# A change to a kernel

A Trainium2 kernel in raw Bass. Each change is traced through the code before it is run; then its result is given, and at the end why.

## The inputs

From the reference program:

~~~python
kernel_name = 'mk_xattn_ffn_d1_seqx_r4_51f25f'
~~~

The reference program's inputs, by name, type and shape:

~~~text
x: float32 [4, 512, 512]
itok_BxS_13_99985: int32 [4, 512]
ctx_2048: float32 [4, 512, 512]
L0_ffn_router_w: float32 [8, 512]
L0_ffn_wg: float32 [8, 512, 512]
L0_ffn_wu: float32 [8, 512, 512]
L0_ffn_wd: float32 [8, 512, 512]
~~~

## The kernel

This version passes the check below. Parts that the changes do not touch are left out, as marked.

~~~python
from contextlib import ExitStack
import concourse.bass as bass
from concourse import mybir
ALU = mybir.AluOpType
ACT = mybir.ActivationFunctionType
X = mybir.AxisListType.X
F32 = mybir.dt.float32
F32R = mybir.dt.float32r
BF16 = mybir.dt.bfloat16
F16 = mybir.dt.float16
I8 = mybir.dt.int8
I16 = mybir.dt.int16
I32 = mybir.dt.int32
U32 = mybir.dt.uint32
P = 128
N = 2048
D = 512
K = D // P
TILES = N // P
E1, E2 = 4, 8
B1 = TILES + E1 - 1
B2 = TILES + E2 - 1
MATS = 3 * E2
ID_STEP = 25000 // E1
EPS = 1e-5
QMAX = 127.0
CAP = N + P
FILLER_BLOCK = E2 * CAP
SCRATCH_ROWS = FILLER_BLOCK + P
ROW = D + 8
RSTD, INV, SCALE, NEG, TOKEN, CUBE, RATIO = range(D, D + 7)
BEYOND = 1.0e9
MASKED = 1 << 20
EARLY, EARLY_AFTER = 5, 14
FULL = 9
RUNS = 2 * E2 + 1
DVE_COLS = 512
RING, ROWS = 5, 3
WARM_UP = (9, 3)
TICKS, STEPS = B1 + 1, B2 + 5
GROUPS = [range(0, 3), range(3, EARLY), range(EARLY, FULL), range(9, 11), range(11, 15), range(15, 19), range(19, B2)]
EXTRA = (21, 22)
ORDER = [m for m in range(MATS) if m not in EXTRA]
ABOVE = 2
assert len(ORDER) == TICKS + ABOVE
X_MATRIX = 19
X_USERS = range(RING - 1, B1, RING)
SUM_PIECES = 4
EXTRA_CUTS = (0, 704, 1376, 2048)
SCALE_PIECES = len(EXTRA_CUTS) - 1
FIRST_PIECE = (3, 11)
EXTRA_SUMS = {FIRST_PIECE[i] + j: (i, j) for i in range(2) for j in range(SUM_PIECES)}
EXTRA_TOTAL = {FIRST_PIECE[i] + SUM_PIECES: i for i in range(2)}
EXTRA_MEAN = {FIRST_PIECE[i] + SUM_PIECES + 1: i for i in range(2)}
EXTRA_SCALES = {FIRST_PIECE[i] + SUM_PIECES + 1 + j: (i, j) for i in range(2) for j in range(SCALE_PIECES)}
EXTRA_CUT = {FIRST_PIECE[i] + SUM_PIECES + 1 + SCALE_PIECES: i for i in range(2)}
def moe_program(nc, x_in, tokens_in, ctx_in, router_in, weights_in, out):
    with ExitStack() as whole:
        stack = [whole]
        def sb(name, shape, dt):
            return stack[-1].enter_context(nc.sbuf_tensor(name, shape, dt))
        def sem(name):
            return whole.enter_context(nc.semaphore(name))
        x1_rows = nc.dram_tensor("x1_rows", [SCRATCH_ROWS, ROW], F32).ap()
        bank = [whole.enter_context(nc.psum_tensor(f"bank{i}", [P, D], F32)) for i in range(8)]
# ... lines 66 to 78 left out
        before = sb("before", [P, P], F32)
# ... lines 80 to 95 left out
        earlier = sb("earlier", [P, E1 * TILES], F32)
# ... lines 97 to 168 left out
        def spare(matrix, n, dt):
            first = matrix * K * D
            return ternary[:, first:first + n].bitcast(dt)
# ... lines 172 to 179 left out
        def staged_of(i):
            return staged_early[i - 2] if i in (2, 3) else staged[i % 2][:, :]
# ... lines 182 to 201 left out
        def pairs(transposed):
            return transposed.bitcast(I8)
        def side(halves, k):
            return halves.rearrange("p (c t two) -> p c two t", two=2, t=P)[:, k // 2, k % 2, :]
        def down_bank(b):
            return {B2 - 2: u_ps[1], B2 - 1: g_ps[1]}.get(b, d_ps[b % 2])
# ... lines 208 to 241 left out
        slots_ready, experts2_ready, blocks_ready = (sem(n) for n in ("slots_ready", "experts2_ready", "blocks_ready"))
        spread_ready, by_slot_ready = sem("spread_ready"), sem("by_slot_ready")
        x1_in = [sem(f"x1_in{s}") for s in range(B2)]
        first_sizes, sizes = sem("first_sizes"), sem("sizes")
        t8_ready, tT_ready, qT_ready = (sem(n) for n in ("t8_ready", "tT_ready", "qT_ready"))
        g_ready, u_ready, relu_ready, relu2_ready = (sem(n) for n in ("g_ready", "u_ready", "relu_ready", "relu2_ready"))
# ... lines 248 to 251 left out
        HOT_TILES = [(0, 6), (6, 12), (12, TILES)]
        def landed(b):
            return 16 * (b // ROWS + 1)
        def group_of(s):
            return next(i for i, slots in enumerate(GROUPS) if s in slots)
        def sizes_of(group):
            early = group_of(EARLY) - 1
            return 3 * min(group, early) + 6 * max(group - early, 0)
        def norm2_at(b):
            return 7 * min(b, EARLY_AFTER + 1) + 5 * max(b - EARLY_AFTER - 1, 0)
# ... lines 262 to 266 left out
            def load_context(e):
                sp.dma_start(ctx_raw[e], ctx_in[e]).then_inc(ctx_in_sem[e], 16)
# ... lines 269 to 300 left out
            def load(s):
                first = sp.value_load(base[s >= EARLY][s:s + 1, 0:1], min_val=0, max_val=SCRATCH_ROWS - P)
                sp.dma_start(cols_of([s], 0, ROW), x1_rows[bass.ds(first, P)]).then_inc(x1_in[s], 16)
# ... lines 304 to 367 left out
            def high_halves(e):
                pool.wait_ge(ctx_lo_ready, e)
                pool.wait_ge(ctx_in_sem[e], 16)
                pool.tensor_copy(ctx_hi[:, e * K * D:(e + 1) * K * D], ctx_raw[e]).then_inc(pool_hi_ready, 1)
            def inverse_deviation(b):
                if not 0 <= b < B1:
                    return
                if b >= 2:
                    pool.wait_ge(p_ready, b - 1)
                pool.wait_ge(var_ready, b + 1)
                pool.tensor_tensor(rstd1[b % 2][:, :], var_eps[b % 2][:, :], half_powers[:, 0:1], ALU.pow)\
                    .then_inc(rstd1_ready, 1)
            def quantising(b):
                deviation_of(b)
                steps_of(b)
            def deviation_of(b):
                if not 0 <= b < B1:
                    return
                s, r = ln2[b % 2], row[b % ROWS]
                pool.wait_ge(squares_ready, b + 1)
                pool.tensor_scalar(s[:, 2:3], s[:, 1:2], 1e-10 / D, 1e-10 * EPS, ALU.mult, ALU.add).then_inc(norm2, 1)
                pool.tensor_copy(r[:, TOKEN:TOKEN + 1].bitcast(I32), gather1[:, b:b + 1]).then_inc(norm2, 1)
            def steps_of(b):
                roots_of(b)
                scale_of(b)
                ratio_of(b)
                cube_of(b)
            def roots_of(b):
                if not 0 <= b < B1:
                    return
                s, r = ln2[b % 2], row[b % ROWS]
                pool.wait_ge(norm2, norm2_at(b) + 1)
                pool.wait_ge(largest_ready, b + 1)
                pool.tensor_tensor(r[:, RSTD:INV + 1], s[:, 2:4], half_powers[:, :], ALU.pow).then_inc(norm2, 1)
            def scale_of(b):
                if not 0 <= b < B1:
                    return
                r = row[b % ROWS]
                pool.wait_ge(norm2, norm2_at(b) + 3)
                pool.tensor_scalar(r[:, SCALE:SCALE + 1], r[:, INV:INV + 1], r[:, RSTD:RSTD + 1], QMAX,
                                   ALU.min, ALU.mult).then_inc(norm2, 1)
            def ratio_of(b):
                if not 0 <= b < B1:
                    return
                s, r = ln2[b % 2], row[b % ROWS]
                pool.wait_ge(norm2, norm2_at(b) + 3)
                pool.tensor_scalar(r[:, RATIO:RATIO + 1], r[:, INV:INV + 1], s[:, 3:4], r[:, RSTD:RSTD + 1],
                                   ALU.mult, ALU.mult).then_inc(norm2, 1)
# ... lines 416 to 424 left out
            def place(b):
                if not 0 <= b < B1:
                    return
                if b >= ROWS:
                    pool.wait_ge(row_out[b % ROWS], landed(b - ROWS))
                pool.wait_ge(index_ready, b + 1)
                pool.tensor_scalar(store_at[b % ROWS][:, :], index_f[b % 2][:, :], pad1[:, b:b + 1], None, ALU.add)\
                    .then_inc(store_at_ready, 1)
            def store(b):
                if not 0 <= b < B1:
                    return
                pool.wait_ge(store_at_ready, b + 1)
                pool.wait_ge(norm2, norm2_at(b + 1))
                pool.indirect_dma_start(x1_rows, bass.IndirectOffsetOnAxis(ap=store_at[b % ROWS][:, :], axis=0),
                                        row[b % ROWS][:, :], None, bounds_check=last_place, oob_is_err=False)\
                    .then_inc(row_out[b % ROWS], 16)
# ... lines 441 to 497 left out
            def output_scale(b):
                if group_of(b) == 0:
                    pool.wait_ge(first_sizes, 3)
                else:
                    pool.wait_ge(sizes, sizes_of(group_of(b)))
                pool.wait_ge(amax_ready, b + 1)
                pool.tensor_scalar(out_scale[:, b:b + 1], fac[b % 2][:, 0:1], least_max[:, b:b + 1],
                                   down_size[:, b:b + 1], ALU.max, ALU.mult).then_inc(out_scale_ready, 1)
# ... lines 506 to 539 left out
        def _(act):
            act.preload_act_table(ACT.Silu)
            def high_halves(e):
                act.wait_ge(ctx_in_sem[e], 16)
                nc.scalar.activation(ctx_hi[:, e * K * D:(e + 1) * K * D], ctx_raw[e], ACT.Copy)\
                    .then_inc(ctx_hi_ready, 1)
# ... lines 546 to 559 left out
            def scale_part(i):
                m = ORDER[i]
                act.wait_ge(w_scale_ready, i + 1)
                nc.scalar.activation(ternary[:, m * K * D + DVE_COLS:(m + 1) * K * D].bitcast(I16),
                                     staged_of(i)[:, DVE_COLS:], ACT.Copy, scale=w_scale[:, m:m + 1])\
                    .then_inc(act_part, 1)
            def sum_piece(x, j):
                n = K * D // SUM_PIECES
                act.wait_ge(extra_in, 16 * (x + 1))
                if x or j:
                    act.wait_ge(extra_abs_ready, SUM_PIECES * x + j)
                nc.scalar.activation(dump[:, :], extra[:, j * n:(j + 1) * n], ACT.Abs,
                                     accum_out=extra_sum[:, SUM_PIECES * x + j:SUM_PIECES * x + j + 1])\
                    .then_inc(extra_abs_ready, 1)
# ... lines 574 to 577 left out
                    act.wait_ge(extra_abs_ready, SUM_PIECES * (x + 1))
                else:
                    act.wait_ge(extra_part, SCALE_PIECES * x + j)
                nc.scalar.activation(ternary[:, m * K * D + first:m * K * D + end].bitcast(I16),
                                     extra[:, first:end], ACT.Copy, scale=w_scale[:, m:m + 1])\
                    .then_inc(extra_part, 1)
            def evict_pT(b):
                if not 0 <= b < B1:
                    return
                act.wait_ge(pT_ready, b + 1)
                nc.scalar.activation(pT_hi[:, :], pT_ps[:, :], ACT.Copy).then_inc(pT_hi_ready, 1)
            def square(b):
                if not 0 <= b < B1:
                    return
                act.wait_ge(mean2_ready, b + 1)
                if b >= 1:
                    act.wait_ge(largest_ready, b)
                nc.scalar.activation(squares[:, :], row[b % ROWS][:, 0:D], ACT.Square,
                                     bias=row[b % ROWS][:, NEG:NEG + 1],
                                     accum_out=ln2[b % 2][:, 1:2]).then_inc(squares_ready, 1)
            def silu(b):
                if not 0 <= b < B1:
                    return
                act.wait_ge(a_ready, b + 1)
                act.wait_ge(rstd1_ready, b + 1)
                if b >= 1:
                    act.wait_ge(pT_ready, b)
                nc.scalar.activation(p[:, :], a_ps[b % 2][:, :], ACT.Silu, scale=rstd1[b % 2][:, :])\
                    .then_inc(sil_ready, 1)
            def evict_x1T(b):
                if not 0 <= b < B1:
                    return
                act.wait_ge(x1T_ready, b + 1)
                if b >= 1:
                    act.wait_ge(logits_ready, b)
                nc.scalar.activation(x1T[:, :], x1T_ps[:, :], ACT.Copy).then_inc(x1T_copied, 1)
            def evict_hT(b):
                if not 0 <= b < B1:
                    return
                act.wait_ge(hT_ready, b + 1)
                if b >= 1:
                    act.wait_ge(a_ready, b)
                nc.scalar.activation(hT_hi[:, :], hT_ps[:, :], ACT.Copy).then_inc(hT_hi_ready, 1)
            def evict_tT(b):
                if not 0 <= b < B2:
                    return
                act.wait_ge(tT_ready, b + 1)
                if b >= 2:
                    act.wait_ge(u_ready, b - 1)
                else:
                    act.wait_ge(a_ready, B1)
                nc.scalar.activation(qT[b % 2][:, :], pairs(tT_ps), ACT.Copy).then_inc(qT_ready, 1)
            def relu_of(b):
                if not 0 <= b < B2:
                    return
                act.wait_ge(g_ready, b + 1)
                if b >= 1:
                    act.wait_ge(relu2_ready, b)
                nc.scalar.activation(relu[:, :], g_ps[b % 2][:, :], ACT.Relu).then_inc(relu_ready, 1)
            def square_of(b):
                if not 0 <= b < B2:
                    return
                act.wait_ge(relu_ready, b + 1)
                if b >= 1:
                    act.wait_ge(prod_ready, b)
                nc.scalar.activation(relu2[:, :], relu[:, :], ACT.Square).then_inc(relu2_ready, 1)
            def evict_rT(b):
                if not 0 <= b < B2:
                    return
                act.wait_ge(rT_ps_ready, b + 1)
                if b >= 2:
                    act.wait_ge(d_ready, b - 1)
                nc.scalar.activation(rT[b % 2][:, :], pairs(rT_ps), ACT.Copy).then_inc(rT_ready, 1)
            def quantise_last(half):
                cols = slice(half * D // 2, (half + 1) * D // 2)
                if half == 0:
                    act.wait_ge(r_scale_ready, B2)
                    act.wait_ge(rT_ps_ready, B2 - 1)
                nc.scalar.activation(r8[:, cols], prod[(B2 - 1) % 2][:, cols], ACT.Copy,
                                     scale=fac[(B2 - 1) % 2][:, 2:3]).then_inc(r8_ready, 1)
            def evict_last(half):
                act.wait_ge(rT_ps_ready, B2 + half)
                if half == 0:
                    act.wait_ge(d_ready, B2 - 2)
                nc.scalar.activation(rT[(B2 - 1) % 2][:, half * D // 2:(half + 1) * D // 2],
                                     pairs(last_ps[half]), ACT.Copy).then_inc(rT_ready, 1)
            def copy_by_slot(late):
                act.wait_ge(blocks_ready, late + 1)
                nc.scalar.activation(by_slot[late][:, :], by_slot_ps[late], ACT.Copy).then_inc(by_slot_ready, 1)
            def quantise_prod(b):
                if not 0 <= b < B2:
                    return
                act.wait_ge(r_scale_ready, b + 1)
                if b >= 1:
                    act.wait_ge(rT_ps_ready, b)
                nc.scalar.activation(r8[:, :], prod[b % 2][:, :], ACT.Copy, scale=fac[b % 2][:, 2:3])\
                    .then_inc(r8_ready, 1)
            high_halves(0)
            sum_abs(0)
            high_halves(1)
            sum_abs(1)
            evict_hT(0)
            scale_part(0)
            scale_part(1)
            silu(0)
            evict_hT(1)
            evict_pT(0)
            sum_abs(2)
            silu(1)
            evict_hT(2)
            scale_part(2)
            sum_abs(3)
            for t in range(2, TICKS):
                evict_pT(t - 1)
                if t == 2:
                    sum_abs(2 + ABOVE)
                square(t - 2)
                silu(t)
                evict_x1T(t - 2)
                evict_hT(t + 1)
                if t == 2:
                    scale_part(3)
                if t < B1:
                    scale_part(t + ABOVE)
                if t in EXTRA_SCALES:
                    scale_piece(*EXTRA_SCALES[t])
                if t != B1 - 1:
                    sum_abs(min(t, B1 - 1) + 1 + ABOVE)
                if t in EXTRA_SUMS:
                    sum_piece(*EXTRA_SUMS[t])
            evict_tT(0)
            square(B1 - 1)
            evict_x1T(B1 - 1)
            scale_part(B1 + ABOVE)
            evict_tT(1)
            copy_by_slot(0)
            relu_of(0)
            square_of(0)
            evict_tT(2)
            relu_of(1)
            square_of(1)
            quantise_prod(0)
            evict_tT(3)
            for u in range(2, B2 - 1):
                relu_of(u)
                if u in (3, 4, B2 - 2):
                    evict_tT(u + 1)
                square_of(u)
                if 4 < u < B2 - 2:
                    evict_tT(u + 1)
                if u == 4:
                    copy_by_slot(1)
                evict_rT(u - 2)
                quantise_prod(u - 1)
            relu_of(B2 - 1)
            square_of(B2 - 1)
            quantise_prod(B2 - 2)
            evict_rT(B2 - 3)
            evict_rT(B2 - 2)
            for half in range(2):
                quantise_last(half)
            for half in range(2):
                evict_last(half)
        @block.vector
        def _(dve):
            chain = sem("chain")
            count = [0]
            def link(ins):
                count[0] += 1
                ins.then_inc(chain, 1)
                dve.wait_ge(chain, count[0])
            dve.wait_ge(made, 2)
            dve.tensor_copy(iota[:, :], iota_i[:, :])
            dve.tensor_copy(iota16[:, :], iota_i[:, :]).then_inc(iota_read, 1)
            dve.tensor_copy(token1[:, :], token1_i[:, :])
            dve.memset(at_least[:, 0:TILES], 1.0)
            link(dve.memset(at_least[:, E1 * TILES:], 0.0))
            dve.wait_ge(token_in, 16)
            wide = [P, E1 - 1, TILES]
            link(dve.scalar_tensor_tensor(at_least[:, TILES:E1 * TILES].rearrange("p (e t) -> p e t", t=TILES),
                                          iota[:, 1:E1, None].to_broadcast(wide), float(ID_STEP),
                                          token_ids[:, None, :].to_broadcast(wide), ALU.mult, ALU.is_le))
            link(dve.tensor_tensor(member[:, :], at_least[:, 0:E1 * TILES], at_least[:, TILES:], ALU.subtract))
            m3 = member[:, :].rearrange("p (e t) -> p e t", e=E1)
            blocks, blocks_sum, excess, excess_sum, start, lift, per_expert = (small[:, i, :] for i in range(7))
            blocks = blocks.bitcast(I32)
            count_ps = bank[5][:, 0:E1]
            dve.tensor_reduce(per_expert, m3, X, ALU.add).then_inc(counting, 1)
            dve.wait_ge(made, 3)
            link(dve.tensor_tensor_scan(scan[:, :], ones_wide, member[:, :], 0.0, ALU.mult, ALU.add))
            link(dve.tensor_tensor(earlier[:, :], scan[:, :], member[:, :], ALU.subtract))
            dve.sem_inc(sorting, 1)
            dve.wait_ge(sort_pe, 1)
            link(dve.tensor_scalar(blocks, count_ps, 1.0 / P, 0.5 - 0.5 / P, ALU.max, ALU.add))
            link(dve.tensor_tensor(excess, blocks, count_ps, ALU.subtract))
            link(dve.tensor_tensor_scan(excess_sum, ones[:, 0:E1], excess, 0.0, ALU.mult, ALU.add))
            link(dve.tensor_tensor(lift, excess_sum, excess, ALU.subtract))
            wide = [P, E1, TILES]
            dve.wait_ge(sort_pe, 2)
            rank3 = bank[7][:, 0:E1 * TILES].rearrange("p (e t) -> p e t", e=E1)
            placed3 = placed[:, :].rearrange("p (e t) -> p e t", e=E1)
            link(dve.scalar_tensor_tensor(placed3, small[:, 5, :, None].to_broadcast(wide), float(P), rank3,
                                          ALU.mult, ALU.add))
            link(dve.tensor_tensor(placed3, placed3, m3, ALU.mult))
            link(dve.tensor_reduce(place[:, :], placed[:, :].rearrange("p (e t) -> p t e", e=E1), X, ALU.add))
            link(dve.tensor_scalar(place_block[:, :], place[:, :], 1.0 / P, 0.5 / P - 0.5, ALU.mult, ALU.add))
            dve.scalar_tensor_tensor(place_row[:, :], place_block[:, :], -float(P), place[:, :], ALU.mult, ALU.add)\
                .then_inc(placing, 1)
            wide = [P, TILES, B1]
            link(dve.tensor_tensor(block_hot, iota[:, None, 0:B1].to_broadcast(wide),
                                   place_block[:, :, None].to_broadcast(wide), ALU.is_equal))
            dve.tensor_tensor(block_hot, block_hot, token1[:, :, None].to_broadcast(wide), ALU.mult)\
                .then_inc(blocks_hot_ready, 1)
            dve.wait_ge(placing, 1)
            for first, end in HOT_TILES:
                wide = [P, end - first, P]
                dve.tensor_tensor(row_hot[:, first:end, :], iota16[:, None, :].to_broadcast(wide),
                                  place_row[:, first:end, None].to_broadcast(wide), ALU.is_equal).then_inc(hot_ready, 1)
            link(dve.tensor_tensor_scan(blocks_sum, ones[:, 0:E1], blocks, 0.0, ALU.mult, ALU.add))
            link(dve.tensor_tensor(start, blocks_sum, blocks, ALU.subtract))
            dve.wait_ge(router_landed, 16)
            dve.tensor_reduce(router_sum[:, :], router[:, :].rearrange("p (k e) -> p e k", k=K), X,
                              ALU.add).then_inc(router_sum_ready, 1)
            table_ps = bank[6][:, 0:B1]
            dve.wait_ge(sort_pe, 3)
            dve.tensor_scalar(gather1[:, :], table_ps, -1.0, 0.0, ALU.add, ALU.max).then_inc(sorted1, 1)
            wide = [P, B1, E1 - 1]
            started13 = started1[:, :].rearrange("p (b e) -> p b e", b=B1)
            link(dve.tensor_tensor(started13, iota[:, 0:B1, None].to_broadcast(wide),
                                   small[:, 4:5, 1:].to_broadcast(wide), ALU.is_ge))
            link(dve.tensor_reduce(expert1_f[:, :], started13, X, ALU.add))
            dve.tensor_copy(expert1[:, :], expert1_f[:, :]).then_inc(experts1_ready, 1)
            dve.tensor_scalar(pad1[:, :], table_ps, 0.0, BEYOND, ALU.is_equal, ALU.mult).then_inc(tables1_ready, 1)
            dve.tensor_scalar(valid[:, :], table_ps, 0.0, None, ALU.is_gt).then_inc(table_read, 1)
            dve.wait_ge(made, 8)
            dve.tensor_copy(ident16[:, :], ident[:, :])
            dve.tensor_copy(before16[:, :], before[:, :])
            dve.tensor_scalar(expert_block[:, :], iota[:, 0:E2], float(CAP // P), 1.0, ALU.mult, ALU.add)
            dve.tensor_copy(early_reached[:, E2 + 1:], token1[:, 0:1])
            dve.tensor_copy(late_reached[:, RUNS + 1:], token1[:, 0:1])
            dve.tensor_copy(ones16[:, :], ones[:, :])
            dve.tensor_scalar(from16[:, :], before[:, :], -1.0, 1.0, ALU.mult, ALU.add)
            dve.tensor_scalar(ebase16[:, :], iota[:, 0:E2], float(CAP // P), 1.0, ALU.mult,
                              ALU.add).then_inc(consts_ready, 1)
            router3 = router[:, :].rearrange("p (k e) -> p k e", k=K)
            dve.wait_ge(router_mean_ready, 1)
            link(dve.tensor_scalar(router_sum[:, :], router_ps, 1.0 / D, None, ALU.mult))
            dve.tensor_tensor(router3, router3, router_sum[:, None, :].to_broadcast([P, K, E2]),
                              ALU.subtract).then_inc(centred, 1)
            def low_half(e, part):
                first = part * K * D // 2
                cols = slice(e * K * D + first, e * K * D + first + K * D // 2)
                if part == 0:
                    dve.wait_ge(*((ctx_hi_ready, e + 1) if e < 2 else (pool_hi_ready, e - 1)))
                ins = dve.tensor_tensor(ctx_lo[:, cols], ctx_raw[e][:, first:first + K * D // 2],
                                        ctx_hi[:, cols].bitcast(F32), ALU.subtract)
                if part == 1:
                    ins.then_inc(ctx_lo_ready, 1)
            def mean_of(i):
                m = ORDER[i]
                dve.wait_ge(mean_ready, i + 1)
                dve.tensor_scalar(w_mean[:, m:m + 1], mean_ps[:, 64 + 2 * i:65 + 2 * i], 1.0 / (D * D), EPS,
                                  ALU.mult, ALU.max).then_inc(w_mean_ready, 1)
            def scale_of(i):
                m = ORDER[i]
                dve.wait_ge(w_mean_ready, i + 1)
                dve.reciprocal(w_scale[:, m:m + 1], w_mean[:, m:m + 1]).then_inc(w_scale_ready, 1)
            def scale_part(i):
                m = ORDER[i]
                dve.wait_ge(w_scale_ready, i + 1)
                dve.tensor_scalar(ternary[:, m * K * D:m * K * D + DVE_COLS].bitcast(I16),
                                  staged_of(i)[:, 0:DVE_COLS], w_scale[:, m:m + 1], None, ALU.mult)\
                    .then_inc(dve_part, 1)
            def limit(m):
                cols = slice(m * K * D, (m + 1) * K * D)
                dve.tensor_scalar(ternary[:, cols], ternary[:, cols].bitcast(I16), 1.0, -1.0, ALU.min, ALU.max)\
                    .then_inc(cut_ready, 1)
            def cut(i):
                dve.wait_ge(dve_part, i + 1)
                dve.wait_ge(act_part, i + 1)
                limit(ORDER[i])
            def extra_total(x, i):
                dve.wait_ge(extra_abs_ready, SUM_PIECES * (x + 1))
                dve.tensor_reduce(abs_sum[:, 2 * i + 1:2 * i + 2], extra_sum[:, SUM_PIECES * x:SUM_PIECES * (x + 1)],
                                  X, ALU.add).then_inc(extra_total_ready, 1)
            def extra_mean(x, i):
                m = EXTRA[x]
                dve.tensor_scalar(w_mean[:, m:m + 1], mean_ps[:, 65 + 2 * i:66 + 2 * i], 1.0 / (D * D), EPS,
                                  ALU.mult, ALU.max).then_inc(extra_mean_ready, 1)
            def extra_scale(x):
                m = EXTRA[x]
                dve.wait_ge(extra_mean_ready, x + 1)
                dve.reciprocal(w_scale[:, m:m + 1], w_mean[:, m:m + 1]).then_inc(extra_scale_ready, 1)
            def extra_cut(x):
                dve.wait_ge(extra_part, SCALE_PIECES * (x + 1))
                limit(EXTRA[x])
            def moments_of(b):
                if not 0 <= b < B1:
                    return
                dve.wait_ge(x_in_sem[b % RING], 16 * (b // RING + 1))
                dve.bn_stats(stats[:, :], x[b % RING]).then_inc(stats_ready, 1)
            def aggregate(b):
                if not 0 <= b < B1:
                    return
                dve.wait_ge(stats_ready, b + 1)
                dve.bn_aggr(moments[b % 2][:, :], stats[:, :]).then_inc(moments_ready, 1)
            def variance(b):
                if not 0 <= b < B1:
                    return
                dve.wait_ge(moments_ready, b + 1)
                dve.tensor_scalar(var_eps[b % 2][:, :], moments[b % 2][:, 1:2], EPS, None, ALU.add)\
                    .then_inc(var_ready, 1)
            def normalise(b):
                if not 0 <= b < B1:
                    return
                dve.wait_ge(moments_ready, b + 1)
                if b >= 1:
                    dve.wait_ge(hT_ready, b)
                dve.tensor_scalar(h[:, :], x[b % RING], moments[b % 2][:, 0:1], None, ALU.subtract)\
                    .then_inc(h_ready, 1)
            def hT_rest(b):
                if not 0 <= b < B1:
                    return
                dve.wait_ge(hT_hi_ready, b + 1)
                dve.tensor_tensor(hT_lo[:, :], hT_ps[:, :], hT_hi[:, :].bitcast(F32), ALU.subtract)\
                    .then_inc(hT_lo_ready, 1)
            def gate(b):
                if not 0 <= b < B1:
                    return
                dve.wait_ge(sil_ready, b + 1)
                dve.scalar_tensor_tensor(p[:, :], a_ps[b % 2][:, :], rstd1[b % 2][:, :], p[:, :],
                                         ALU.mult, ALU.mult).then_inc(p_ready, 1)
# ... lines 910 to 927 left out
            def negative_mean(b):
                if not 0 <= b < B1:
                    return
                dve.wait_ge(x1_ready, b + 1)
                dve.tensor_scalar(row[b % ROWS][:, NEG:NEG + 1], ln2[b % 2][:, 0:1], -1.0 / D, None, ALU.mult)\
                    .then_inc(mean2_ready, 1)
            def largest(b):
                if not 0 <= b < B1:
                    return
                dve.wait_ge(squares_ready, b + 1)
                dve.tensor_scalar(squares[:, :], squares[:, :], 0.0, 1e-37, ALU.max, ALU.max,
                                  accum_out=ln2[b % 2][:, 3:4]).then_inc(largest_ready, 1)
            def top_logits(b):
                if not 0 <= b < B1:
                    return
                dve.wait_ge(logits_ready, b + 1)
                dve.max(best[:, :], logits_ps[:, 0:E2]).then_inc(best_ready, 1)
            def choice(b):
                if not 0 <= b < B1:
                    return
                dve.wait_ge(best_ready, b + 1)
                dve.max_index(best_at[:, :], best[:, :], logits_ps[:, 0:E2]).then_inc(choice_ready, 1)
# ... lines 950 to 965 left out
            def next_link(ins):
                count[0] += 1
                ins.then_inc(chain, 1)
            def after_links():
                dve.wait_ge(chain, count[0])
# ... lines 971 to 1056 left out
            def mean_products():
# ... lines 1058 to 1071 left out
                yield from slot_factors(0, E2, range(EARLY))
            def quantise(b):
                if not 0 <= b < B2:
                    return
                dve.wait_ge(x1_in[b], 16)
                if b >= 2:
                    dve.wait_ge(tT_ready, b - 1)
                else:
                    dve.wait_ge(hT_ready, B1)
                dve.tensor_scalar(t8[b % 2][:, :], cols_of([b], 0, D), cols_of([b], NEG), cols_of([b], SCALE),
                                  ALU.add, ALU.mult).then_inc(t8_ready, 1)
            def product_of(b):
                if not 0 <= b < B2:
                    return
                dve.wait_ge(u_ready, b + 1)
                dve.wait_ge(relu2_ready, b + 1)
                if b >= 2:
                    dve.wait_ge(r8_ready, b - 1)
                dve.tensor_tensor(prod[b % 2][:, :], u_ps[b % 2][:, :], relu2[:, :], ALU.mult)\
                    .then_inc(prod_ready, 1)
            def largest_product(b):
                if not 0 <= b < B2:
                    return
                dve.wait_ge(prod_ready, b + 1)
                if b >= 2:
                    dve.wait_ge(out_scale_ready, b - 1)
                f = fac[b % 2]
                dve.tensor_reduce(f[:, 0:1], prod[b % 2][:, :], X, ALU.max,
                                  apply_absolute_value=True).then_inc(amax_ready, 1)
            def product_scale(b):
                inverse_largest(b)
                scale_from(b)
            def inverse_largest(b):
                if not 0 <= b < B2:
                    return
                f = fac[b % 2]
                dve.wait_ge(amax_ready, b + 1)
                dve.reciprocal(f[:, 1:2], f[:, 0:1]).then_inc(inv_ready, 1)
# ... lines 1110 to 1131 left out
            def output(b):
                if not 0 <= b < B2:
                    return
                dve.wait_ge(d_ready, b + 1)
                dve.wait_ge(out_scale_ready, b + 1)
                dve.scalar_tensor_tensor(cols_of([b], 0, D), down_bank(b)[:, :], out_scale[:, b:b + 1],
                                         cols_of([b], 0, D), ALU.mult, ALU.add).then_inc(out_ready, 1)
            dve.wait_ge(gathering, 1)
            mean_of(0)
            scale_of(0)
            low_half(0, 0)
            moments_of(0)
            aggregate(0)
            normalise(0)
            variance(0)
            low_half(0, 1)
            mean_of(1)
            scale_of(1)
            hT_rest(0)
            low_half(1, 0)
            moments_of(1)
            aggregate(1)
            normalise(1)
            variance(1)
            scale_part(0)
            gate(0)
            hT_rest(1)
            low_half(1, 1)
            scale_part(1)
            pT_rest(0)
            moments_of(2)
            aggregate(2)
            normalise(2)
            variance(2)
            low_half(2, 0)
            gate(1)
            mean_of(2)
            scale_of(2)
            hT_rest(2)
            low_half(2, 1)
            scale_part(2)
            moments_of(3)
            aggregate(3)
            variance(3)
            early, factors = early_slots(), mean_products()
            for t in range(2, TICKS):
                interlude = early if t == EARLY_AFTER + 4 else iter(())
                residual(t - 2)
                top_logits(t - 3)
                negative_mean(t - 2)
                next(interlude, None)
                choice(t - 3)
                next(interlude, None)
                one_hot(t - 3)
                next(interlude, None)
                normalise(t + 1)
                if t == 3:
                    low_half(3, 1)
                next(interlude, None)
                pT_rest(t - 1)
                if t == 2:
                    mean_of(3)
                    scale_of(3)
                    low_half(3, 0)
                next(interlude, None)
                largest(t - 2)
                next(interlude, None)
                if t == 2:
                    scale_part(3)
                next(interlude, None)
                gate(t)
                if t < B1:
                    mean_of(t + ABOVE)
                    if t in EXTRA_MEAN:
                        extra_mean(EXTRA_MEAN[t], t + ABOVE)
                    scale_of(t + ABOVE)
                    if t in EXTRA_MEAN:
                        extra_scale(EXTRA_MEAN[t])
                    scale_part(t + ABOVE)
                next(interlude, None)
                if t < B1:
                    row_index(t - 3)
                next(interlude, None)
                hT_rest(t + 1)
                next(interlude, None)
                moments_of(t + 2)
                next(interlude, None)
                aggregate(t + 2)
                variance(t + 2)
                for _ in interlude:
                    pass
                if 5 <= t < 9:
                    cut(t - 5)
                if t in EXTRA_TOTAL:
                    extra_total(EXTRA_TOTAL[t], t + 1 + ABOVE)
                if t in EXTRA_CUT:
                    extra_cut(EXTRA_CUT[t])
                if 2 < t != B1 - 1:
                    cut(t + ABOVE - 1)
                if t == B1 - 2:
                    cut(t + ABOVE)
            quantise(0)
            row_index(B1 - 3)
            residual(B1 - 1)
            negative_mean(B1 - 1)
            quantise(1)
            mean_of(B1 + ABOVE)
            scale_of(B1 + ABOVE)
            next(factors)
            top_logits(B1 - 2)
            next(factors)
            choice(B1 - 2)
            next(factors)
            one_hot(B1 - 2)
            for _ in factors:
                pass
            largest(B1 - 1)
            row_index(B1 - 2)
            scale_part(B1 + ABOVE)
            top_logits(B1 - 1)
            choice(B1 - 1)
            one_hot(B1 - 1)
            quantise(2)
            cut(B1 + ABOVE)
            row_index(B1 - 1)
            product_of(0)
            first_factors()
            largest_product(0)
            product_scale(0)
            quantise(3)
            late = late_slots()
            next(late)
            product_of(1)
            for _ in range(4):
                next(late)
            largest_product(1)
            product_scale(1)
            quantise(4)
            next(late)
            product_of(2)
            largest_product(2)
            product_scale(2)
            for _ in late:
                pass
            quantise(5)
            product_of(3)
            for u in range(4, STEPS):
                largest_product(u - 1)
                if u > 4:
                    quantise(u + 1)
                if u in (B2 - 2, B2):
                    output(u - 4)
                inverse_largest(u - 1)
                if u not in (B2 - 2, B2):
                    output(u - 4)
                scale_from(u - 1)
                product_of(u)
        @block.tensor
        def _(pe):
            pe.wait_ge(part_made, 1)
            pe.wait_ge(counting, 1)
            pe.matmul(bank[5][:, 0:E1], part_of_block, small[:, 6, :], start=True, stop=True).then_inc(sort_pe, 1)
            pe.wait_ge(made, 6)
            width = E1 * TILES
            pe.matmul(bank[7][:, 0:width], before[:, :], member[:, :], start=True, stop=False)
            pe.wait_ge(sorting, 1)
            pe.matmul(bank[7][:, 0:width], ones[:, :], earlier[:, :], start=False, stop=True).then_inc(sort_pe, 1)
            pe.wait_ge(blocks_hot_ready, 1)
            def table_part(first, end):
                for t in range(first, end):
                    last = pe.matmul(bank[6][:, 0:B1], row_hot[:, t, :], block_hot[:, t, :],
                                     start=(t == 0), stop=(t == TILES - 1))
                return last
            for i, (first, end) in enumerate(HOT_TILES):
                pe.wait_ge(hot_ready, i + 1)
                last = table_part(first, end)
            last.then_inc(sort_pe, 1)
            pe.wait_ge(router_sum_ready, 1)
            pe.matmul(router_ps, ones[:, :], router_sum[:, :], start=True, stop=True).then_inc(router_mean_ready, 1)
            pe.wait_ge(table_read, 1)
            pe.wait_ge(consts_ready, 1)
            pe.matmul(counts_ps, ones16[:, :], ebase16[:, :], start=True, stop=True)
            def transpose1(ps, src):
                for k in range(K):
                    last = pe.transpose(ps[:, k * P:(k + 1) * P], src[:, k * P:(k + 1) * P], ident[:, :])
                return last
            def product1(ps, hi, lo, e, b=None, ahead=None):
                pairs = [(hi, ctx_hi), (hi, ctx_lo), (lo, ctx_hi)]
                for n, (left, right) in enumerate(pairs):
                    if n == 1 and b == 0:
                        pe.wait_ge(ctx_lo_ready, 1)
                    if n == 1 and b == 1:
                        pe.wait_ge(ctx_lo_ready, e + 1)
                    if n == 2 and b in (0, 1):
                        pe.wait_ge(hT_lo_ready, b + 1)
                    if n == 2 and ahead is not None:
                        ahead()
                    for k in range(K):
                        last = pe.matmul(ps[:, :], left[:, k * P:(k + 1) * P],
                                         right[:, bass.ds(e * (K * D) + k * D, D)],
                                         start=(n == 0 and k == 0), stop=(n == 2 and k == K - 1))
                return last
            expert_of = {}
            def load_expert(b):
                if 0 <= b < B1:
                    expert_of[b] = pe.value_load(expert1[0:1, b:b + 1], min_val=0, max_val=E1 - 1)
            def sum_mean(i):
                t = i - ABOVE
                n = 2 if t in EXTRA_MEAN else 1
                pe.wait_ge(abs_ready, i + 1)
                if n == 2:
                    pe.wait_ge(extra_total_ready, EXTRA_MEAN[t] + 1)
                if i >= 1:
                    pe.wait_ge(w_mean_ready, i)
                pe.matmul(mean_ps[:, 64 + 2 * i:64 + 2 * i + n], ones[:, :], abs_sum[:, 2 * i:2 * i + n],
                          start=False, stop=True, skip_group_check=True).then_inc(mean_ready, 1)
            def transpose_h(b):
                if not 0 <= b < B1:
                    return
                pe.wait_ge(h_ready, b + 1)
                if b >= 1:
                    pe.wait_ge(hT_lo_ready, b)
                transpose1(hT_ps, h).then_inc(hT_ready, 1)
            def first_product(b):
                if not 0 <= b < B1:
                    return
                if b < 2:
                    pe.wait_ge(hT_hi_ready, b + 1)
                    pe.wait_ge(ctx_hi_ready, b + 1)
                    pe.wait_ge(centred, 1)
                else:
                    pe.wait_ge(hT_lo_ready, b + 1)
                    pe.wait_ge(p_ready, b - 1)
                if 2 <= b < E1:
                    pe.wait_ge(ctx_lo_ready, expert_of[b] + 1)
                if b == E1:
                    pe.wait_ge(ctx_lo_ready, E1)
                product1(a_ps[b % 2], hT_hi, hT_lo, expert_of[b], b).then_inc(a_ready, 1)
            def transpose_p(b):
                if not 0 <= b < B1:
                    return
                pe.wait_ge(p_ready, b + 1)
                if b >= 1:
                    pe.wait_ge(pT_lo_ready, b)
                transpose1(pT_ps, p).then_inc(pT_ready, 1)
            def second_product(b):
                if not 0 <= b < B1:
                    return
                ahead = None
                if b < B1 - 1:
                    pe.wait_ge(pT_lo_ready, b + 1)
                if b == B1 - 2:
                    def ahead():
                        transpose_p(B1 - 1)
                if b == B1 - 1:
                    pe.wait_ge(pT_hi_ready, B1)
                    def ahead():
                        pe.wait_ge(pT_lo_ready, B1)
                if b >= 1:
                    pe.wait_ge(x1_ready, b)
                product1(y_ps, pT_hi, pT_lo, expert_of[b], ahead=ahead).then_inc(y_ready, 1)
            def transpose_x1(b):
                if not 0 <= b < B1:
                    return
                pe.wait_ge(x1_ready, b + 1)
                if b >= 1:
                    pe.wait_ge(x1T_copied, b)
                transpose1(x1T_ps, row[b % ROWS]).then_inc(x1T_ready, 1)
            def logits(b):
                if not 0 <= b < B1:
                    return
                pe.wait_ge(x1T_copied, b + 1)
                if b >= 1:
                    pe.wait_ge(choice_ready, b)
                for k in range(K):
                    last = pe.matmul(logits_ps[:, 0:E2], x1T[:, k * P:(k + 1) * P],
                                     router[:, k * E2:(k + 1) * E2], start=(k == 0), stop=(k == K - 1))
                last.then_inc(logits_ready, 1)
            def rank(b):
                if not 0 <= b < B1:
                    return
                pe.wait_ge(onehot_ready, b + 1)
                if b > EARLY_AFTER:
                    pe.wait_ge(counts_read, 1)
                pe.matmul(counts_ps, before16[:, :], onehot[b % 2][:, :], start=False, stop=True,
                          skip_group_check=True).then_inc(ranked, 1)
            def count_in(b):
                if not 0 <= b < B1:
                    return
                pe.wait_ge(index_ready, b + 1)
                pe.matmul(counts_ps, from16[:, :], onehot[b % 2][:, :], start=False, stop=True,
                          skip_group_check=True).then_inc(counted, 1)
            def transpose2(ps, src):
                for c in range(K // 2):
                    last = pe.transpose(ps[:, c * P:(c + 1) * P],
                                        src[:, 2 * c * P:2 * (c + 1) * P].bitcast(BF16), ident16[:, :])
                return last
# ... lines 1429 to 1437 left out
            def load_ffn_expert(b):
                if not 0 <= b < B2:
                    return
                if b in (0, EARLY):
                    pe.wait_ge(experts2_ready, 1 if b < EARLY else 2)
                ffn_expert[b] = pe.value_load(expert2[b >= EARLY][b:b + 1, 0:1], min_val=0, max_val=E2 - 1)
            def spread_means(late):
                if late:
                    pe.wait_ge(counts_read, 2)
                else:
                    pe.wait_ge(x1_ready, B1)
                pe.wait_ge(spread_ready, late + 1)
                n = 3 * (B2 - EARLY) if late else 2 * EARLY
                pe.matmul(by_slot_ps[late], ones[:, :], spread[:, 0:n], start=True, stop=True).then_inc(blocks_ready, 1)
            def transpose_q(b):
                if not 0 <= b < B2:
                    return
                pe.wait_ge(t8_ready, b + 1)
                if b >= 1:
                    pe.wait_ge(qT_ready, b)
                    if b == EARLY + 1:
                        pe.wait_ge(by_slot_ready, 2)
                else:
                    pe.wait_ge(hT_lo_ready, B1)
                transpose2(tT_ps, t8[b % 2]).then_inc(tT_ready, 1)
            def gate_product(b):
                if not 0 <= b < B2:
                    return
                pe.wait_ge(qT_ready, b + 1)
                if b >= 2:
                    pe.wait_ge(relu_ready, b - 1)
                if b == 0:
                    pe.wait_ge(cut_ready, MATS - 1)
                    pe.wait_ge(p_ready, B1)
                if b == 1:
                    pe.wait_ge(by_slot_ready, 1)
                product2(g_ps[b % 2], qT[b % 2], ffn_expert[b], 0).then_inc(g_ready, 1)
            def up_product(b):
                if not 0 <= b < B2:
                    return
                if b >= 2:
                    pe.wait_ge(prod_ready, b - 1)
                if b == 0:
                    pe.wait_ge(pT_lo_ready, B1)
                if b == 1:
                    pe.wait_ge(x1T_copied, B1)
                product2(u_ps[b % 2], qT[b % 2], ffn_expert[b], 1).then_inc(u_ready, 1)
            def transpose_r(b):
                if not 0 <= b < B2:
                    return
                pe.wait_ge(r8_ready, b + 1)
                if b >= 1:
                    pe.wait_ge(rT_ready, b)
                else:
                    pe.wait_ge(choice_ready, B1)
                transpose2(rT_ps, r8).then_inc(rT_ps_ready, 1)
            def transpose_last(half):
                pe.wait_ge(r8_ready, B2 + half)
                if half == 0:
                    pe.wait_ge(rT_ready, B2 - 1)
                else:
                    pe.wait_ge(qT_ready, B2)
                pe.transpose(last_ps[half], r8[:, 2 * half * P:2 * (half + 1) * P].bitcast(BF16),
                             ident16[:, :]).then_inc(rT_ps_ready, 1)
            def down_product(b):
                if not 0 <= b < B2:
                    return
                pe.wait_ge(rT_ready, b + 1)
                if b == 0:
                    pe.wait_ge(cut_ready, MATS)
                    pe.wait_ge(p_ready, B1 - 1)
                elif b == B2 - 2:
                    pe.wait_ge(prod_ready, B2 - 1)
                elif b == B2 - 1:
                    pe.wait_ge(relu_ready, B2 - 1)
                elif b > 1:
                    pe.wait_ge(out_ready, b - 1)
                ahead = None
                if b == B2 - 1:
                    def ahead():
                        pe.wait_ge(rT_ready, B2 + 1)
                product2(down_bank(b), rT[b % 2], ffn_expert[b], 2, ahead=ahead).then_inc(d_ready, 1)
            def warm_up(n):
                for _ in range(n):
                    pe.matmul(bank[3][:, :], iota16[:, :], iota16[:, None, :].to_broadcast([P, K, P]),
                              start=True, stop=True)
            sum_mean(0)
            pe.wait_ge(experts1_ready, 1)
            load_expert(0)
            warm_up(WARM_UP[0])
            transpose_h(0)
            sum_mean(1)
            warm_up(WARM_UP[1])
            first_product(0)
            load_expert(1)
            transpose_h(1)
            transpose_p(0)
            first_product(1)
            load_expert(2)
            transpose_h(2)
            sum_mean(2)
            second_product(0)
            for t in range(2, B1):
                transpose_p(t - 1)
                first_product(t)
                load_expert(t + 1)
                if t == 2:
                    sum_mean(3)
                rank(t - 3)
                transpose_x1(t - 2)
                transpose_h(t + 1)
                sum_mean(t + ABOVE)
                second_product(t - 1)
                logits(t - 2)
                count_in(t - 3)
            transpose_x1(B1 - 2)
            second_product(B1 - 1)
            rank(B1 - 3)
            logits(B1 - 2)
            count_in(B1 - 3)
            transpose_q(0)
            load_ffn_expert(0)
            transpose_x1(B1 - 1)
            sum_mean(B1 + ABOVE)
            gate_product(0)
            logits(B1 - 1)
            rank(B1 - 2)
            transpose_q(1)
            spread_means(0)
            count_in(B1 - 2)
            up_product(0)
            load_ffn_expert(1)
            rank(B1 - 1)
            gate_product(1)
            transpose_q(2)
            count_in(B1 - 1)
            up_product(1)
            load_ffn_expert(2)
            gate_product(2)
            transpose_q(3)
            up_product(2)
            load_ffn_expert(3)
            transpose_r(0)
            for u in range(3, B2 - 2):
                gate_product(u)
                up_product(u)
                load_ffn_expert(u + 1)
                if u == 4:
                    spread_means(1)
                transpose_q(u + 1)
                transpose_r(u - 2)
                down_product(u - 3)
            gate_product(B2 - 2)
            load_ffn_expert(B2 - 1)
            transpose_q(B2 - 1)
            transpose_r(B2 - 4)
            up_product(B2 - 2)
            gate_product(B2 - 1)
            down_product(B2 - 5)
            transpose_r(B2 - 3)
            up_product(B2 - 1)
            down_product(B2 - 4)
            transpose_r(B2 - 2)
            down_product(B2 - 3)
            down_product(B2 - 2)
            for half in range(2):
                transpose_last(half)
            down_product(B2 - 1)
def kernel(x, itok_BxS_13_99985, ctx_2048, L0_ffn_router_w, L0_ffn_wg, L0_ffn_wu, L0_ffn_wd):
    import numpy as np
    import concourse.bacc as bacc
    from concourse.bass_utils import run_bass_kernel_spmd
    def chunked(w):
        n = w.shape[0]
        w = w.transpose(0, 2, 1).reshape(n, K, P, w.shape[1])
        return np.ascontiguousarray(w.transpose(0, 2, 1, 3).reshape(n, P, -1))
    def paired(w):
        n = w.shape[0]
        w = w.transpose(0, 2, 1).reshape(n, K // 2, P, 2, w.shape[1])
        return np.ascontiguousarray(w.transpose(0, 2, 1, 3, 4).reshape(n, P, -1))
    wg, wu, wd = (np.asarray(w) for w in (L0_ffn_wg, L0_ffn_wu, L0_ffn_wd))
    arrays = {
        "x_rows": np.ascontiguousarray(np.asarray(x).reshape(N, D)),
        "token_ids_in": np.ascontiguousarray(np.asarray(itok_BxS_13_99985).reshape(TILES, P).T),
        "ctx_chunks": chunked(np.asarray(ctx_2048)),
        "router_chunks": chunked(np.asarray(L0_ffn_router_w)[None])[0],
        "weight_chunks": paired(np.stack([wg, wu, wd], axis=1).reshape(MATS, D, D)),
    }
    nc = bacc.Bacc("TRN2", target_bir_lowering=False, num_devices=1, dynamic_dma_scratch_size=4096)
    args = [nc.dram_tensor(name, a.shape, mybir.dt.from_np(a.dtype), kind="ExternalInput").ap()
            for name, a in arrays.items()]
    out = nc.dram_tensor("out_rows", (N, D), F32, kind="ExternalOutput").ap()
    moe_program(nc, *args, out)
    r = run_bass_kernel_spmd(nc, [arrays], core_ids=[0])
    return np.asarray(r.results[0]["out_rows"]).reshape(np.asarray(x).shape)
~~~

## The check

Each version is built for the chip and then run in the instruction-level simulator with its race detector on. The run must end, and the outputs must be finite and agree with the reference within bounds. A version can fail by a data race, a semaphore race, a deadlock, NaN or inf, wrong values, a read of memory that it has not written, or a refusal by the build. The simulator fills memory that was never written with NaN and refuses most reads of bytes that still belong to an earlier tile.

## Change 1, to the kernel above

~~~diff
--- before.py
+++ after.py
@@ -720,11 +720,9 @@
             evict_tT(3)
             for u in range(2, B2 - 1):
                 relu_of(u)
-                if u in (3, 4, B2 - 2):
+                if u > 2:
                     evict_tT(u + 1)
                 square_of(u)
-                if 4 < u < B2 - 2:
-                    evict_tT(u + 1)
                 if u == 4:
                     copy_by_slot(1)
                 evict_rT(u - 2)
@@ -1277,8 +1275,7 @@
             product_of(3)
             for u in range(4, STEPS):
                 largest_product(u - 1)
-                if u > 4:
-                    quantise(u + 1)
+                quantise(u + 2)
                 if u in (B2 - 2, B2):
                     output(u - 4)
                 inverse_largest(u - 1)
@@ -1580,11 +1577,11 @@
             transpose_r(0)
             for u in range(3, B2 - 2):
                 gate_product(u)
+                transpose_q(u + 1)
                 up_product(u)
                 load_ffn_expert(u + 1)
                 if u == 4:
                     spread_means(1)
-                transpose_q(u + 1)
                 transpose_r(u - 2)
                 down_product(u - 3)
             gate_product(B2 - 2)
~~~

### Trace

1. The hunks in order.
 - ACT, loop `for u in range(2, B2 - 1)`: `evict_tT(u + 1)` now precedes `square_of(u)` for every u > 2. Touched: tT_ps, qT, qT_ready.
 - DVE, loop `for u in range(4, STEPS)`: `quantise(u + 1)` under `u > 4` becomes an unconditional `quantise(u + 2)`. Touched: t8, x1_in, tT_ready, t8_ready.
 - PE, loop `for u in range(3, B2 - 2)`: `transpose_q(u + 1)` moves from after `spread_means(1)` to just after `gate_product(u)`. Touched: tT_ps, by_slot_ps[1], tT_ready.

2. ACT coverage. B2 = 23, so u runs 2..21. The old conditions gave evict_tT(4), (5), then 6..21, then 22. The new one gives 4..22 once each, and evict_tT(3) stays ahead of the loop. The order of b is unchanged, so the qT_ready counts hold.

3. ACT waits. Does evicting before squaring block anything? evict_tT(u+1) needs `act.wait_ge(u_ready, b - 1)`, which is up_product(u-1), and tT_ready u+2, which is transpose_q(u+1). On PE that transpose now follows gate_product(u) directly, with up_product(u) behind it. Neither needs square_of(u): up_product(u) waits for prod_ready u-1. At u = 21, the unrolled tail already has transpose_q(22) before up_product(21). No cycle.

4. DVE coverage. quantise(5) is issued before the loop. Then u = 4 gives 6, u = 5 gives 7, u = 20 gives 22, and u ≥ 21 returns at `if not 0 <= b < B2`. Nothing is skipped or repeated.

5. DVE buffer reuse. Can quantise(6) overwrite t8[0] too soon? It waits for tT_ready ≥ 5, so transpose_q(4) has finished reading t8[0]. At u = 20, quantise(22) waits for tT_ready ≥ 21, which is transpose_q(20), issued in PE trip 19 after gate_product(19). That transpose needs t8_ready 21, from quantise(20) in DVE trip 18. DVE reaches trip 20 only after product_of(19), whose up_product(19) follows that transpose. The wait is met. x1_in[6] belongs to the same group as slot 5 (`range(EARLY, FULL)`), and each slot has its own semaphore; the loads' other waits are left out.

6. PE, first trip u = 3: transpose_q(4) needs t8_ready 5 and qT_ready 4. quantise(4) is well before DVE's loop, and evict_tT(3) is before ACT's loop. tT_ps is free when qT_ready is 4.

7. PE, trip u = 4, where spread_means(1) sits. Old order: gate_product(4), up_product(4), spread_means(1), transpose_q(5). New order: gate_product(4), transpose_q(5), up_product(4), spread_means(1). Where is by_slot_ps[1]? Its declaration is left out, but transpose_q contains `if b == EARLY + 1:` / `pe.wait_ge(by_slot_ready, 2)`. That makes transpose_q(6), whose only output is tT_ps, wait for copy_by_slot(1), whose only PSUM input is by_slot_ps[1]. The two therefore share a bank. The bytes must be disjoint, since the old transpose_q(5) came between spread_means(1) and the copy and the passing result survived.

8. Old ordering of that bank: gate_product(4) waits for qT_ready 5, so evict_tT(4) was over before spread_means(1) wrote. Then transpose_q(5) followed on the same engine, and ACT read the bank for evict_tT(5) only at tT_ready 6, after both PE writes. The copy came next on ACT, and transpose_q(6) waited for it.

9. New ordering: transpose_q(5) raises tT_ready to 6, which releases ACT's `evict_tT(5)` to read tT_ps. PE goes on through up_product(4), with `pe.wait_ge(prod_ready, b - 1)` = 3, load_ffn_expert(5), and spread_means(1), with counts_read ≥ 2 and spread_ready ≥ 2. Does any of these imply qT_ready 6? prod_ready 3 is product_of(2), long before. The spread values come from late_slots, which DVE drains with `for _ in late: pass` before quantise(5), so they precede transpose_q(5) itself. None waits for evict_tT(5); the next wait on qT_ready 6 is gate_product(5), in the next trip. Thus ACT's read of the bank and PE's matmul write into it are unordered. The Trainium skill's PSUM page says a TensorE write and a ScalarE read of one bank and quadrant at once collide, even on disjoint columns; both span all 128 partitions.

10. Could time separate them? ACT first runs relu_of(4) after g_ready 5, then the eviction, while PE runs one product; the spans are comparable, and no semaphore decides. A race detector needs no actual overlap.

11. Remaining places: transpose_q(6) still waits for by_slot_ready 2, and copy_by_slot(1) still waits for blocks_ready 2. transpose_r and down_product keep their waits. No deadlock found.

12. Forecast: the only fault found is the unordered pair evict_tT(5) read against spread_means(1) write in tT_ps's bank, present on every schedule as a missing order. The bank placement is inferred from the by_slot_ready wait, which leaves a little doubt. A data race is expected.

Verdict before the run: it fails with a data race (chance of passing: 10 in 100).

### Result

The version failed with a data race.

~~~text
PsumBankConflict: PSUM bank conflict (core 0): PE WRITE(bank0) and the earlier Activation READ(bank0) both use PSUM bank 0, partitions 0-31, and nothing orders them: the earlier instruction is Activation instruction #176 and engine PE is only synchronized with Activation instructions through #171.
Prior Instruction I-1663 : ACT Activation wait:S[u_ready]>=4 out=[dt.bfloat16@qT1_set:[[512, 128], [1, 512]]] in=[dt.int8@bank0_set:[[2048, 128], [1, 512]], 0, 1, 0] func=ActivationFunctionType.Copy  update:S[qT_ready]++1
Current Instruction I-5762 :  PE Matmult wait:S[spread_ready]>=2 out=[dt.float32@bank0_set+256:[[512, 128], [1, 54]]] in=[dt.float32@scan_set:[[64, 128], [1, 54]], dt.float32@ones_set:[[128, 128], [1, 128]]] start_tensor_calc=True stop_tensor_calc=True tile_size=(128, 128) tile_position=(0, 0)  update:S[blocks_ready]++1
~~~

## Trying a fix

Step 9 found this pair. I-1663 is `evict_tT(5)` (`u_ready` >= 4) reading bank 0; I-5762 is `spread_means(1)` (`spread_ready` >= 2) writing it, with PE synchronized only through Activation #171, short of #176. The write must precede `transpose_q(5)`, whose `tT_ready` releases that read.

~~~diff
--- before.py
+++ after.py
@@ -1578,9 +1578,9 @@
             for u in range(3, B2 - 2):
                 gate_product(u)
+                if u == 4:
+                    spread_means(1)
                 transpose_q(u + 1)
                 up_product(u)
                 load_ffn_expert(u + 1)
-                if u == 4:
-                    spread_means(1)
                 transpose_r(u - 2)
                 down_product(u - 3)
~~~

`gate_product(4)` has waited for `qT_ready` 5, so `evict_tT(4)` is over before the write, and `evict_tT(5)` starts only at `tT_ready` 6, after it. The DVE drains `late` before `quantise(5)`, which `transpose_q(5)` needs anyway, so the earlier `spread_ready` wait likely closes no cycle. The early transposes and evictions stay. The remaining risk is a left-out load or buffer that `quantise(u + 2)` reaches too soon. Chance of passing: 88 in 100.

The patched version passed the check.

The run confirms that `spread_means(1)` ahead of `transpose_q(5)` passes the check; the patched version was not run on a chip. The patch cures the fault and keeps every part of the change: `transpose_q(5)` still precedes `up_product(4)`, and only stands behind one more matmul and that matmul's waits on `counts_read` and `spread_ready`. The write did not have to precede `transpose_q(5)`: by the printed code a wait on `qT_ready` 6 in `spread_means(1)` would also order the pair, though that was not run. The ACT and DVE hunks were never tested alone.

## Why change 1 failed

Before the change, `gate_product(4)`'s `pe.wait_ge(qT_ready, b + 1)` covered the previous ACT read, and evict_tT(5) waited for a transpose queued behind `spread_means(1)`.

The deciding rule is in the Trainium skill's PSUM page: a TensorE write and a ScalarE read of one bank and quadrant must not coincide, even at disjoint columns. If the two overlap on a chip, PSUM_COLLISION follows and the read mostly returns wrong data; whether they overlap in this kernel is not run.

The trace in hindsight. The forecast before the first run was right, and step 9 decided it.

Step 7 inferred the shared bank from transpose_q(6)'s by_slot_ready wait, because the declarations are left out. The message settles it: both operands lie in bank0, the matmul at bank0_set+256. Step 9's claim about late_slots leaned on a left-out body, though the printed drain `for _ in late:` does precede quantise(5). The patched version moves the counts_read and spread_ready waits ahead of transpose_q(5), and its pass shows that this closes no cycle. Step 8's "The copy came next on ACT" holds only among ACT's reads of that bank, since `square_of(4)` stands between the eviction and the copy.

To carry over. When a TensorE transpose is moved ahead of another TensorE write into the same PSUM bank, check that the second write and the other engine's read of the transpose's result are still ordered, one way or the other, wherever they share a quadrant of that bank, even if the columns differ.
